# A change to a kernel

A Trainium2 kernel in raw Bass. Each change is traced through the code before it is run; then its result is given, and at the end why.

## The inputs

The reference program's inputs, by name, type and shape:

~~~text
x: float32 [8, 512, 256]
ctx_768: float32 [8, 1024, 192]
L0_xattn_w_q: float32 [256, 1024]
L0_xattn_w_kv: float32 [192, 2048]
L0_xattn_w_out: float32 [1024, 256]
L0_xattn_b_out: float32 [256]
L0_ffn_Wr: float32 [256, 8]
L0_ffn_br: float32 [8]
L0_ffn_W1: float32 [8, 256, 256]
L0_ffn_b1: float32 [8, 256]
L0_ffn_W2: float32 [8, 256, 256]
L0_ffn_b2: float32 [8, 256]
L1_xattn_q_w: float32 [256, 256]
L1_xattn_q_b: float32 [256]
L1_xattn_k_w: float32 [256, 192]
L1_xattn_k_b: float32 [256]
L1_xattn_v_w: float32 [256, 192]
L1_xattn_v_b: float32 [256]
L1_xattn_o_w: float32 [256, 256]
L1_xattn_o_b: float32 [256]
L1_ffn_W_in: float32 [256, 1024]
L1_ffn_b_in: float32 [1024]
L1_ffn_W_out: float32 [1024, 256]
L1_ffn_b_out: float32 [256]
~~~

## The kernel

This version passes the check below. Parts that the changes do not touch are left out, as marked.

~~~python
from contextlib import ExitStack
import concourse.bass as bass
from concourse import mybir
F32 = mybir.dt.float32
F32R = mybir.dt.float32r
I32 = mybir.dt.int32
U32 = mybir.dt.uint32
ALU = mybir.AluOpType
ACT = mybir.ActivationFunctionType
AX = mybir.AxisListType
P = 128
B, NQ, D = 8, 512, 256
NK, DC = 1024, 192
DC1 = DC - P
QT = NQ // P
KT = NK // P
DCH = D // P
EPS = 1e-5
H0, HD0 = 16, 64
NP = H0 // 2
SCALE0 = HD0 ** -0.5
# ... lines 22 to 25 left out
H1, HD1 = 16, 16
NG, GH = 4, 4
QD = 32
JQ = D // HD1
SCALE1 = HD1 ** -0.5
FF = 1024
FFT = FF // P
MAGIC = 12582912.0
TINY = 1e-8
GBLK = B * QT
# ... lines 36 to 45 left out
def normalise_rows(nc, dve, xb, stats, mv, veps, rstd, xn, s_ln, s_rstd, b, count):
# ... lines 47 to 55 left out
    for qt in range(QT):
        nc.vector.tensor_scalar(xn[:, qt, :], xb[qt], mv[:, qt, 0:1], rstd[:, qt:qt + 1],
                                ALU.subtract, ALU.mult).then_inc(s_ln, 1)
def first_attention(nc, x_sb, ident, ones, mhalf, d):
    with ExitStack() as ctx:
# ... lines 61 to 64 left out
        def sem(name):
            return ctx.enter_context(nc.semaphore("a0_" + name))
        ctxT = sb("ctxT", [P, 2, NK])
        wv = sb("wv", [P, 2, H0 * HD0])
        wq = sb("wq", [P, 2, DCH, P])
        wk = sb("wk", [P, 2, 2, P])
        wout = sb("wout", [P, NP, D])
        bout = sb("bout", [P, D])
# ... lines 73 to 78 left out
        v_all = sb("v_all", [P, KT, H0 * HD0])
        v_pair = sb("v_pair", [P, 2, KT, P])
        k_hh = sb("k_hh", [P, 2, 2, NK], F32R)
        k_lm = sb("k_lm", [P, 2, 2, NK], F32R)
# ... lines 83 to 91 left out
        ps_t = [psum(f"t{i}", [P, 2, NQ]) for i in range(2)]
        ps_m = psum("m", [P, 2, 512])
# ... lines 94 to 99 stand in the diff
        s_vp = [sem("v_pair0"), sem("v_pair1")]
        s_ln = sem("ln_steps")
# ... lines 102 to 120 left out
        s_sel = sem("selectors")
# ... lines 122 to 125 left out
        s_out = sem("out_projected")
        s_x = sem("x_updated")
# ... lines 128 to 142 stand in the diff
                             ).then_inc(s_w[u], 16)
                sp.dma_start(wk[:, u, 0, :], d["wk"][bass.ds(col, 1), 0:P, :].rearrange("a k n -> k (a n)")
                             ).then_inc(s_w[u], 16)
                sp.dma_start(wk[0:DC1, u, 1, :],
                             d["wk"][bass.ds(col, 1), P:DC, :].rearrange("a k n -> k (a n)")
                             ).then_inc(s_w[u], 16)
            def load_next(nx):
# ... lines 150 to 152 left out
                sp.dma_start(v_pair[:, nx.set], v_all[:, :, bass.ds(nx.p * P, P)]).then_inc(s_vp[nx.set], 16)
            def load_batch(b):
                sp.dma_start(ctxT[:, 0, :], d["ctxT"][bass.ds(b, 1), 0:P, :].rearrange("a k n -> k (a n)")
                             ).then_inc(s_ctx, 16)
                sp.dma_start(ctxT[0:DC1, 1, :],
                             d["ctxT"][bass.ds(b, 1), P:DC, :].rearrange("a k n -> k (a n)")
                             ).then_inc(s_ctx, 16)
                load_w(pair(b, 0), 0)
            def batch(b, last):
                sp.wait_ge(s_va, KT // 2 * (b + 1))
                sp.wait_ge(s_vd, KT // 2 * (b + 1))
                sp.dma_start(v_pair[:, 0], v_all[:, :, 0:P]).then_inc(s_vp[0], 16)
                load_next(pair(b, 1))
                with sp.Fori(0, NP // 2 - 1) as h:
                    load_next(pair_in_loop(b, h, 1))
                    load_next(pair_in_loop(b, h, 2))
                if not last:
# ... lines 170 to 175 stand in the diff
        @block.tensor
        def _(pe):
            def turn_queries(b):
                pe.wait_ge(s_ln, 14 * (b + 1))
                for c in range(DCH):
                    for qt in range(QT):
                        mm = pe.transpose(ps_m[:, c, qt * P:(qt + 1) * P], xn[:, qt, c * P:(c + 1) * P],
                                          ident[:])
                mm.then_inc(s_tr, 1)
            def project(pr, before):
                pe.wait_ge(s_w[pr.set], 48 * pr.loads)
                u = pr.set
                for n in range(2):
                    keys = slice(n * 512, (n + 1) * 512)
                    pe.matmul(ps_m[:, n, :], wk[:, u, 0, :], ctxT[:, 0, keys], start=True, stop=False)
                    pe.matmul(ps_m[:, n, :], wk[0:DC1, u, 1, :], ctxT[0:DC1, 1, keys],
# ... lines 192 to 196 left out
            def max_scores(pr, c):
# ... lines 198 to 206 left out
                pe.matmul(ps_m[:, n, :], q_hl[0:HD0, u, hd, qt * P:(qt + 1) * P],
                          k_hh[0:HD0, u, hd, n * 512:(n + 1) * 512], start=True, stop=True).then_inc(s_mx, 1)
            def max_rows(pr):
                pe.wait_ge(s_mcol, pr.g + 1)
                pe.wait_ge(s_lo, 4 * pr.g + 4)
                for qt in range(QT):
                    mm = pe.matmul(ps_x[HD0:HD0 + 2, qt * P:(qt + 1) * P], mcol[:, pr.set, qt, :],
                                   ident[:], start=True, stop=True)
                mm.then_inc(s_mrow, 1)
            def scores(pr, t, among=None):
# ... lines 217 to 227 left out
                for hd in range(2):
                    if t == 0:
                        pe.wait_ge(s_mkept, 2 * pr.g + 1 + hd)
                    mm = pe.matmul(ps_t[t % 2][:, hd, :], k_lm[0:HD0 + 2, u, hd, keys],
                                   q_hm[0:HD0 + 2, u, hd, :], start=False, stop=True)
                mm.then_inc(s_qk, 1)
            def probs_v(pr, t):
                pe.wait_ge(s_exp, KT * pr.g + t + 1)
                for hd in range(2):
                    mm = pe.matmul(ps_o[hd * HD0:(hd + 1) * HD0, :],
                                   v_pair[:, pr.set, t, hd * HD0:(hd + 1) * HD0], prob[:, t % RING, hd, :],
                                   start=(t == 0), stop=(t == KT - 1))
                mm.then_inc(s_pv, 1)
            def denominators(pr):
                pe.wait_ge(s_acc, (KT - 1) * (pr.g + 2))
                for hd in range(2):
                    mm = pe.matmul(ps_x[hd * HD0:(hd + 1) * HD0, :], ones[:, 0:HD0],
# ... lines 245 to 275 left out
            def project_v(b, t):
                if t >= 2:
                    pe.wait_ge(s_va if t % 2 == 0 else s_vd, KT // 2 * b + t // 2)
                for n in range(2):
                    cols = slice(n * 512, (n + 1) * 512)
                    pe.matmul(ps_t[t % 2][:, n, :], ctxT[:, 0, t * P:(t + 1) * P], wv[:, 0, cols],
                              start=True, stop=False)
                    mm = pe.matmul(ps_t[t % 2][:, n, :], ctxT[0:DC1, 1, t * P:(t + 1) * P],
                                   wv[0:DC1, 1, cols], start=False, stop=True)
                mm.then_inc(s_vps, 1)
            def project_out(b):
                pe.wait_ge(s_ot, NP * (b + 1))
                for qt in range(QT):
                    for hp in range(NP):
                        mm = pe.matmul(out_banks[qt][:, 0:D], oT[:, hp, qt * P:(qt + 1) * P],
                                       wout[:, hp, :], start=(hp == 0), stop=(hp == NP - 1))
                    mm.then_inc(s_out, 1)
                pe.wait_ge(s_x, QT * (b + 1))
            def batch(b, last):
# ... lines 295 to 297 left out
                with pe.Fori(0, NP // 2 - 1) as h:
                    for u in range(2):
                        attend(pair_in_loop(b, h, u), pair_in_loop(b, h, u - 1), pair_in_loop(b, h, u + 1))
                if last:
# ... lines 302 to 309 left out
                            denominators(pair(b, NP - 1))
                        project_v(b + 1, t)
# ... lines 312 to 324 stand in the diff
                    max_scores(first, 2 * t - 2)
                    max_scores(first, 2 * t - 1)
# ... lines 327 to 332 stand in the diff
        @block.scalar
        def _(act):
# ... lines 335 to 340 left out
            def split_high(nx):
                u = nx.set
                act.wait_ge(s_kq, 3 * nx.g + 2)
                for hd in range(2):
                    rows = slice(hd * HD0, (hd + 1) * HD0)
                    nc.scalar.copy(k_hh[rows, u, hd, :], ps_m[rows, :, :].rearrange("p a n -> p (a n)")).then_inc(s_hi, 1)
                act.wait_ge(s_kq, 3 * nx.g + 3)
                for hd in range(2):
                    nc.scalar.copy(q_hl[0:HD0, u, hd, :], ps_x[hd * HD0:(hd + 1) * HD0, :]).then_inc(s_hi, 1)
            def stack_k_high(nx, hd):
                u = nx.set
                act.wait_ge(s_hi, 8 * nx.g + 1 + hd)
                nc.scalar.copy(k_hh[(1 - hd) * HD0:(2 - hd) * HD0, u, hd, :],
                               k_hh[hd * HD0:(hd + 1) * HD0, u, hd, :]).then_inc(s_hi, 1)
            def stack_q_high(nx, hd):
                u = nx.set
                act.wait_ge(s_hi, 8 * nx.g + 3 + hd)
                nc.scalar.copy(q_hm[0:HD0, u, hd, :], q_hl[0:HD0, u, hd, :]).then_inc(s_hi, 1)
            def keep_max_rows(nx):
                act.wait_ge(s_mrow, nx.g + 1)
                for hd in range(2):
                    nc.scalar.copy(q_hm[HD0:HD0 + 2, nx.set, hd, :], ps_x[HD0:HD0 + 2, :]).then_inc(s_mkept, 1)
            def attend(pr, nx, turned=None):
                for t in range(KT):
# ... lines 365 to 367 left out
                    if t == 0 and turned is not None:
                        keep_turned(turned)
# ... lines 370 to 377 left out
            def keep_turned(b):
                act.wait_ge(s_tr, b + 1)
                nc.scalar.copy(xnT[:], ps_m[:]).then_inc(s_xnT, 1)
            def keep_v(b, t):
                act.wait_ge(s_vps, KT * b + t + 1)
                nc.scalar.copy(v_all[:, t, :], ps_t[0][:].rearrange("p a n -> p (a n)")).then_inc(s_va, 1)
            def batch(b, last):
                attend(pair(b, 0), pair(b, 1))
                with act.Fori(0, NP // 2 - 1) as h:
                    for u in range(2):
                        attend(pair_in_loop(b, h, u), pair_in_loop(b, h, u + 1))
                if last:
                    attend(pair(b, NP - 1), None)
                else:
                    attend(pair(b, NP - 1), pair(b + 1, 0), turned=b + 1)
                    act.wait_ge(s_vp[0], 16 * (NP // 2) * (b + 1))
# ... lines 394 to 399 stand in the diff
            for hd in (1, 0):
                stack_k_high(first, hd)
# ... lines 402 to 406 left out
            with act.Fori(0, B - 1) as b:
# ... lines 408 to 410 left out
        def _(dve):
            def rows_of(b):
                return [x_sb[:, bass.ds(b * QT + qt, 1), :].rearrange("p a f -> p (a f)") for qt in range(QT)]
            def split_low(nx):
                u = nx.set
                for hd in range(2):
                    dve.wait_ge(s_hi, 8 * nx.g + 1 + hd)
                    rows = slice(hd * HD0, (hd + 1) * HD0)
                    nc.vector.tensor_tensor(k_lm[0:HD0, u, hd, :],
                                            ps_m[rows, :, :].rearrange("p a n -> p (a n)"),
                                            k_hh[rows, u, hd, :], ALU.subtract).then_inc(s_lo, 1)
                for hd in range(2):
                    dve.wait_ge(s_hi, 8 * nx.g + 3 + hd)
                    nc.vector.tensor_tensor(q_hl[HD0:P, u, hd, :], ps_x[hd * HD0:(hd + 1) * HD0, :],
                                            q_hl[0:HD0, u, hd, :], ALU.subtract).then_inc(s_lo, 1)
# ... lines 426 to 437 left out
            def normalise(pr):
# ... lines 439 to 442 left out
                nc.vector.tensor_tensor(oT[:, pr.p, :] if isinstance(pr.p, int) else
                                        oT[:, bass.ds(pr.p, 1), :].rearrange("p a n -> p (a n)"),
                                        o_raw[:], recip[:], ALU.mult).then_inc(s_ot, 1)
# ... lines 446 to 454 left out
            def keep_v(b, t):
                dve.wait_ge(s_vps, KT * b + t + 1)
                nc.vector.tensor_copy(v_all[:, t, :], ps_t[1][:].rearrange("p a n -> p (a n)")
                                      ).then_inc(s_vd, 1)
            def batch(b, last):
                if not last:
# ... lines 461 to 464 left out
                with dve.Fori(0, NP // 2 - 1) as h:
                    attend(pair_in_loop(b, h, -1), pair_in_loop(b, h, 1))
                    attend(pair_in_loop(b, h, 0), pair_in_loop(b, h, 2))
                attend(pair(b, NP - 2), None if last else pair(b + 1, 0))
                keep_o(pair(b, NP - 1))
                if not last:
# ... lines 471 to 474 left out
                if not last:
# ... lines 476 to 479 left out
                for qt in range(QT):
# ... lines 481 to 492 stand in the diff
            for t in range(KT):
# ... lines 494 to 497 left out
                    take_max(first, 2 * t - 1)
# ... lines 499 to 504 stand in the diff
        @block.gpsimd
        def _(pool):
            def rstd_of(b):
                pool.wait_ge(s_ln, 14 * b + 10)
                nc.gpsimd.tensor_tensor(rstd[:], veps[:], mhalf[:, 0:QT], ALU.pow).then_inc(s_rstd, 1)
            def add_bias(b):
                pool.wait_ge(s_ln, 14 * b + 14)
                xb = x_sb[:, bass.ds(b * QT, QT), :]
                nc.gpsimd.tensor_tensor(xb, xb, bout[:].unsqueeze(1).to_broadcast([P, QT, D]),
# ... lines 514 to 524 left out
            def batch(b, last):
                if not last:
                    rstd_of(b + 1)
                    add_bias(b + 1)
                with pool.Fori(0, NP // 2) as h:
# ... lines 530 to 537 stand in the diff
            batch(B - 1, True)
def experts(nc, x_sb, ident, mhalf, d):
    with ExitStack() as ctx:
# ... lines 541 to 544 left out
        def sem(name):
            return ctx.enter_context(nc.semaphore("e_" + name))
# ... lines 547 to 574 left out
        s_const = sem("const")
        s_x8 = sem("x8")
        s_rt = sem("route_dve")
# ... lines 578 to 589 left out
        s_x = sem("x_updated")
        block = ctx.enter_context(nc.Block())
        @block.sync
        def _(sp):
            sp.dma_start(wr[:], d["wr"].rearrange("(c k) n -> k c n", k=P)).then_inc(s_const, 16)
            sp.dma_start(br[:], d["br"]).then_inc(s_const, 16)
            sp.dma_start(x8[:], x_sb[0:1, 0:GBLK:QT, :]).then_inc(s_x8, 16)
            sp.wait_ge(s_rt, 8)
            sp.dma_start(chosen_row[:], chosen[:]).then_inc(s_row, 16)
# ... lines 599 to 605 stand in the diff
                        one = bass.ds(e, 1)
                        sp.dma_start(w1[:, u, k], d["w1"][one].rearrange("e (c k) n -> k (e c) n", k=P)
# ... lines 608 to 615 left out
        def _(pe):
            pe.wait_ge(s_rt, 4)
            for c in range(DCH):
                mm = pe.transpose(ps_y[:, 0, c * B:(c + 1) * B], xn8[:, c * P:(c + 1) * P], ident[0:B, 0:B])
            mm.then_inc(s_re, 1)
            pe.wait_ge(s_rt, 5)
            pe.wait_ge(s_const, 32)
# ... lines 623 to 637 stand in the diff
                    pe.wait_ge(s_w[u], 128 * (i + 1))
                    for k in range(2):
                        for ft in range(FT):
                            n = 2 * k + ft
                            pe.wait_ge(s_g, 4 * b + n - 1 if n > 0 else 4 * b)
                            for c in range(DCH):
                                mm = pe.matmul(ps_h[:, ft, :], w1[:, u, k, c, ft * P:(ft + 1) * P],
# ... lines 645 to 663 stand in the diff
                        act.wait_ge(s_h, 4 * b + n + 1)
                        if n == 0:
                            act.wait_ge(s_y, QT * b)
# ... lines 667 to 672 stand in the diff
            nc.vector.bn_stats(st8[:], x8[:]).then_inc(s_rt, 1)
            dve.wait_ge(s_rt, 1)
            nc.vector.bn_aggr(mv8[:], st8[:]).then_inc(s_rt, 1)
            dve.wait_ge(s_rt, 2)
            nc.vector.tensor_scalar(ve8[:], mv8[:, 1:2], EPS, None, ALU.add).then_inc(s_rt, 1)
            dve.wait_ge(s_rp, 1)
            nc.vector.tensor_scalar(xn8[:], x8[:], mv8[:, 0:1], rs8[:], ALU.subtract, ALU.mult).then_inc(s_rt, 1)
            dve.wait_ge(s_re, 1)
            nc.vector.tensor_copy(x8T[:], ps_y[:, 0, 0:DCH * B].rearrange("p (c b) -> p c b", c=DCH)
                                  ).then_inc(s_rt, 1)
            dve.wait_ge(s_re, 2)
            dve.wait_ge(s_const, 32)
            nc.vector.tensor_tensor(logits[:], ps_y[0:B, 1, 0:NE], br[:], ALU.add).then_inc(s_rt, 1)
            dve.wait_ge(s_rt, 6)
# ... lines 687 to 697 stand in the diff
                        dve.wait_ge(s_bt, 3 * (b + 1))
# ... lines 699 to 714 stand in the diff
                    nc.gpsimd.tensor_tensor(bias[:], b2[:, u, 0, :], b2[:, u, 1, :], ALU.add).then_inc(s_bt, 1)
                    pool.wait_ge(s_bt, 3 * b + 1)
                    nc.gpsimd.tensor_tensor(bias[:], bias[:], mhalf[:, 0:1].to_broadcast([P, D]), ALU.mult
                                            ).then_inc(s_bt, 1)
                    pool.wait_ge(s_bt, 3 * b + 2)
# ... lines 720 to 725 stand in the diff
            return ctx.enter_context(nc.sbuf_tensor("a1_" + name, shape, dt))
        def psum(name, shape):
            return ctx.enter_context(nc.psum_tensor("a1_" + name, shape, F32))
        def sem(name):
            return ctx.enter_context(nc.semaphore("a1_" + name))
        RB = 4
        ctxT = sb("ctxT", [P, 2, NK])
        wqp = sb("wqp", [P, DCH, NG, P])
        wvp = sb("wvp", [P, 2, NG, P])
        wv = sb("wv", [P, 2, D])
# ... lines 736 to 746 left out
        v_all = sb("v_all", [P, KT, H1, QD])
        vh = sb("vh", [P, 2, NK], F32R)
        vl = sb("vl", [P, 2, NK], F32R)
        qh = sb("qh", [P, 2, NQ], F32R)
        ql = sb("ql", [P, 2, NQ], F32R)
        vs = sb("vs", [P, 2, GH, NK], F32R)
        qs = sb("qs", [P, 2, GH, NQ], F32R)
        prob = sb("prob", [P, RB, GH, NQ])
        o_rows = sb("o_rows", [P, JQ, QD])
# ... lines 756 to 758 left out
        mhalfs = sb("mhalves", [P, 2, QT, GH, 2])
        mcol = sb("mcol", [P, 2, QT, GH])
# ... lines 761 to 765 left out
        s_const = sem("const")
# ... lines 767 to 774 left out
        s_kq = sem("vq_projected")
        s_hi = sem("vq_split_hi")
# ... lines 777 to 782 stand in the diff
        s_mrow = sem("max_rows")
        s_mkept = sem("max_rows_kept")
# ... lines 785 to 793 left out
        s_x = sem("x_updated")
        s_xs = sem("x_stored")
        NCONST = 10
        CMB = 2 * QT * GH
        STACK = 6 * GH * 16
        block = ctx.enter_context(nc.Block())
        @block.sync
        def _(sp):
            for t, a in ((wqp, "q1_wp"), ):
                sp.dma_start(t[:], d[a].rearrange("(c k) g n -> k c g n", k=P)).then_inc(s_const, 16)
            sp.dma_start(wvp[:, 0], d["v1_wp"][0:P]).then_inc(s_const, 16)
            sp.dma_start(wvp[0:DC1, 1], d["v1_wp"][P:DC]).then_inc(s_const, 16)
            sp.dma_start(wv[:, 0], d["v1_w"][0:P]).then_inc(s_const, 16)
            sp.dma_start(wv[0:DC1, 1], d["v1_w"][P:DC]).then_inc(s_const, 16)
            for t, a in ((bqp, "q1_b"), (bvp, "v1_bp"), (bv, "v1_b"), (bo, "o1_b")):
                sp.dma_start(t[:], d[a]).then_inc(s_const, 16)
            sp.dma_start(wo[:], d["o1_w"].rearrange("(c p) n -> p c n", p=P)).then_inc(s_const, 16)
            def stack(G, n, u, first=False):
# ... lines 812 to 815 left out
                for h in range(GH):
                    rows = slice(QD * h, QD * (h + 1))
                    for dst, src in ((0, vh), (1, vh), (2, vl)):
                        sp.dma_start(vs[QD * dst:QD * (dst + 1), u, h, :].bitcast(F32),
                                     src[rows, u, :].bitcast(F32)).then_inc(s_st[u], 16)
                    for dst, src in ((0, qh), (1, ql), (2, qh)):
                        sp.dma_start(qs[QD * dst:QD * (dst + 1), u, h, :].bitcast(F32),
                                     src[rows, u, :].bitcast(F32)).then_inc(s_st[u], 16)
            def load_context(b):
                sp.dma_start(ctxT[:, 0, :], d["ctxT"][bass.ds(b, 1), 0:P, :].rearrange("a k n -> k (a n)")
                             ).then_inc(s_ctx, 16)
                sp.dma_start(ctxT[0:DC1, 1, :],
                             d["ctxT"][bass.ds(b, 1), P:DC, :].rearrange("a k n -> k (a n)")
                             ).then_inc(s_ctx, 16)
            def batch(b, left):
# ... lines 831 to 839 left out
                sp.wait_ge(s_x, QT * (b + 1))
                sp.dma_start(x_dram.rearrange("(t p) f -> p t f", p=P)[:, bass.ds(b * QT, QT), :],
                             x_sb[:, bass.ds(b * QT, QT), :]).then_inc(s_xs, 16)
# ... lines 843 to 845 left out
            with sp.Fori(0, B - 2) as b:
# ... lines 847 to 851 left out
        def _(pe):
            def turn_queries(b, c):
                pe.wait_ge(s_ln, 14 * (b + 1))
                for qt in range(QT):
                    mm = pe.transpose(ps_x[:, qt * P:(qt + 1) * P], xn[:, qt, c * P:(c + 1) * P], ident[:])
                mm.then_inc(s_tr, 1)
            def project(G, n, c, between=None):
                if c > 0:
                    pe.wait_ge(s_lo, 3 * G + c)
                if c < 2:
# ... lines 862 to 865 left out
                    pe.matmul(ps_x[:], wvp[0:DC1, 1, n, :], ctxT[0:DC1, 1, keys],
# ... lines 867 to 872 left out
            def max_scores(G, u, c):
                qt, h, k = c // (2 * GH), c // 2 % GH, c % 2
# ... lines 875 to 878 left out
                rows = slice(QD * h, QD * (h + 1))
                pe.matmul(ps_m[:, k, :], qh[rows, u, qt * P:(qt + 1) * P], vh[rows, u, k * 512:(k + 1) * 512],
                          start=True, stop=True).then_inc(s_mx, 1)
            def max_rows(G, u):
                pe.wait_ge(s_mc, G + 1)
                for qt in range(QT):
                    mm = pe.matmul(ps_x[3 * QD:3 * QD + GH, qt * P:(qt + 1) * P], mcol[:, u, qt, :], ident[:],
                                   start=True, stop=True)
                mm.then_inc(s_mrow, 1)
            def scores(G, u, t, j):
# ... lines 889 to 893 left out
                for h in range(2):
                    mm = pe.matmul(ps_t[j][:, h, :], vs[:, u, 2 * j + h, keys], qs[:, u, 2 * j + h, :],
                                   start=True, stop=True)
                mm.then_inc(s_qk, 1)
            def probs_v(G, n, t):
                pe.wait_ge(s_exp, 2 * KT * G + 2 * t + 2)
                for h in range(GH):
                    mm = pe.matmul(ps_o[QD * h:QD * (h + 1), :], v_all[:, t, GH * n + h, :],
# ... lines 902 to 938 left out
            def project_v(b, t):
# ... lines 940 to 942 left out
                pe.matmul(o, ctxT[:, 0, t * P:(t + 1) * P], wv[:, 0, :], start=True, stop=False)
                pe.matmul(o, ctxT[0:DC1, 1, t * P:(t + 1) * P], wv[0:DC1, 1, :],
                          start=False, stop=True).then_inc(s_vps, 1)
            def turn_outputs(b):
                for n in range(NG):
                    pe.wait_ge(s_on, NG * b + n + 1)
                    for c in range(DCH):
                        mm = pe.transpose(ps_m[:, c, n * P:(n + 1) * P], o_n[:, n, c * P:(c + 1) * P], ident[:])
                mm.then_inc(s_otr, 1)
            def batch(b, left):
# ... lines 953 to 964 left out
                for qt in range(QT):
                    for c in range(DCH):
                        mm = pe.matmul(out_banks[qt][:, 0:D], oT[:, c, qt * P:(qt + 1) * P],
                                       wo[:, c, :], start=(c == 0), stop=(c == DCH - 1))
# ... lines 969 to 982 stand in the diff
                for c in range(3):
                    project(n, n, c)
            for t in range(KT):
                project_v(0, t)
                for c in range(CMB * t // KT, CMB * (t + 1) // KT):
# ... lines 988 to 993 stand in the diff
            batch(B - 1, 0)
        @block.scalar
        def _(act):
# ... lines 997 to 1007 left out
            def keep_turned(b, c):
                act.wait_ge(s_tr, DCH * b + c + 1)
                nc.scalar.copy(xnT[:, c, :].rearrange("p (j r) -> p r j", j=JQ),
                               ps_x[:].rearrange("p (r j) -> p r j", j=JQ)).then_inc(s_xnT, 1)
            def keep_max_rows(G, u):
                act.wait_ge(s_mrow, G + 1)
                for j in range(2):
                    nc.scalar.copy(qs[3 * QD:3 * QD + GH, u, 2 * j:2 * j + 2, :],
                                   ps_x[3 * QD:3 * QD + GH, :].unsqueeze(1).to_broadcast([GH, 2, NQ])
                                   ).then_inc(s_mkept, 1)
            def attend(b, n, left):
# ... lines 1019 to 1022 left out
                for t in range(KT):
                    exps(G, t, 0)
                    exps(G, t, 1)
                    if ahead and n == 2 and t in (0, 2):
                        keep_turned(b + 1, t // 2)
# ... lines 1028 to 1031 left out
            def batch(b, left):
                for n in range(NG):
# ... lines 1034 to 1046 stand in the diff
            batch(B - 2, 1)
            batch(B - 1, 0)
        @block.vector
        def _(dve):
            def rows_of(b):
                return [x_sb[:, bass.ds(b * QT + qt, 1), :].rearrange("p a f -> p (a f)") for qt in range(QT)]
# ... lines 1053 to 1059 left out
            def take_max(G, u, c):
                qt, h, k = c // (2 * GH), c // 2 % GH, c % 2
# ... lines 1062 to 1072 left out
            def divide(G, n):
                dve.wait_ge(s_oraw, G + 1)
                nc.vector.reciprocal(recip[:], o_rows[:, :, HD1]).then_inc(s_rec, 1)
                dve.wait_ge(s_rec, G + 1)
                nc.vector.tensor_tensor(o_n[:, n, :].rearrange("p (j f) -> p j f", j=JQ), o_rows[:, :, 0:HD1],
                                        recip[:].unsqueeze(2).to_broadcast([P, JQ, HD1]), ALU.mult
# ... lines 1079 to 1096 left out
            def keep_v(b, t):
                dve.wait_ge(s_vps, KT * b + t + 1)
                nc.vector.tensor_tensor(v_all[:, t, :, 0:HD1],
                                        ps_t[t % 2][:, t // 2 % 2, 0:D].rearrange("p (h f) -> p h f", h=H1),
                                        bv[:].rearrange("p (h f) -> p h f", h=H1), ALU.add).then_inc(s_vk, 1)
            def normalise_batch(b):
                normalise_rows(nc, dve, rows_of(b), stats, mv, veps, rstd, xn, s_ln, s_rstd, b, b + 1)
            def batch(b, left):
# ... lines 1105 to 1108 left out
                if left:
                    for t in range(KT):
                        keep_v(b + 1, t)
                        if left == 2 and t == 3:
                            dve.wait_ge(s_tr, DCH * (b + 2))
                            normalise_batch(b + 2)
                dve.wait_ge(s_bias, b + 1)
                xb = rows_of(b)
# ... lines 1117 to 1133 stand in the diff
            for t in range(KT):
                keep_v(0, t)
# ... lines 1136 to 1139 left out
            normalise_batch(1)
            with dve.Fori(0, B - 2) as b:
                batch(b, 2)
            batch(B - 2, 1)
# ... lines 1144 to 1149 stand in the diff
                nc.gpsimd.tensor_tensor(rstd[:], veps[:], mhalf[:, 0:QT], ALU.pow).then_inc(s_rstd, 1)
                pool.wait_ge(s_ln, 14 * b + 14)
                xb = x_sb[:, bass.ds(b * QT, QT), :]
                nc.gpsimd.tensor_tensor(xb, xb, bo[:].unsqueeze(1).to_broadcast([P, QT, D]),
                                        ALU.add).then_inc(s_bias, 1)
def round_clipped(nc, dve, out, in_, scale, least, most, sem, before):
    nc.vector.tensor_scalar(out, in_, scale, least, ALU.mult, ALU.max).then_inc(sem, 1)
# ... lines 1157 to 1160 left out
def quantised_layer(nc, ident, ones, mhalf, d, x_dram, out):
    x_view = x_dram.rearrange("(t p) f -> p t f", p=P)
    out_view = out.rearrange("(t p) f -> p t f", p=P)
    with ExitStack() as ctx:
# ... lines 1165 to 1168 left out
        def sem(name):
            return ctx.enter_context(nc.semaphore("f_" + name))
        hid = sb("hid", [P, FFT, B * NQ])
        wout = sb("wout", [P, FFT, D])
        bin_ = sb("b_in", [P, FFT])
        bout = sb("b_out", [P, D])
# ... lines 1175 to 1183 left out
        amax = {k: [sb(f"amax_{k}{n}", s) for n, s in enumerate(([P, 1], [1, 1], [1, 1], [P, 1], [P, 1], [P, 1]))]
                for k in "xh"}
        def whole_amax(block, key, cols, steps, turned):
            part, row, low, every, scale, inv = amax[key]
            @block.tensor
            def _(pe):
                pe.wait_ge(steps, 1)
                pe.transpose(ps_a[0:1, 0:P], part[:], ident[:]).then_inc(turned, 1)
# ... lines 1192 to 1194 left out
            def _(dve):
                nc.vector.tensor_reduce(part[:], cols[:], AX.X, ALU.max).then_inc(steps, 1)
# ... lines 1197 to 1205 left out
                nc.vector.tensor_scalar(scale[:], every[:], 32767.0, None, ALU.mult).then_inc(steps, 1)
                dve.wait_ge(steps, 6)
                nc.vector.reciprocal(inv[:], scale[:]).then_inc(steps, 1)
                if key == "x":
                    dve.wait_ge(steps, 7)
                    nc.vector.tensor_scalar(h_scale[:], win_inv[:], inv[:], None, ALU.mult).then_inc(steps, 1)
        with ExitStack() as ab:
            win = sb("win", [P, DCH, FF], to=ab)
            xnT = sb("xnT", [P, DCH, B * NQ], to=ab)
            with ExitStack() as a:
# ... lines 1216 to 1235 left out
                with nc.Block() as block:
                    @block.sync
                    def _(sp):
                        sp.dma_start(winT[:], d["winT"].rearrange("(t p) k -> p t k", p=P)).then_inc(s_win, 16)
                        sp.dma_start(wout[:], d["wout2"].rearrange("(t p) n -> p t n", p=P)).then_inc(s_wout, 16)
                        sp.dma_start(bin_[:], d["b_in"]).then_inc(s_wout, 16)
                        sp.dma_start(bout[:], d["b_out2"]).then_inc(s_wout, 16)
                        with sp.Fori(0, B // 2) as i:
                            for u in range(2):
                                b = 2 * i + u
                                sp.wait_ge(s_ln, 28 * i + 14 * u)
                                sp.dma_start(xt[:, u], x_view[:, bass.ds(b * QT, QT), :]).then_inc(s_xl[u], 16)
                        sp.wait_ge(s_wout, 48)
                    @block.tensor
                    def _(pe):
                        for r in range(2):
                            pe.wait_ge(s_wq, 15)
                            pe.wait_ge(s_wk, r)
                            for c in range(DCH):
                                for t in range(4):
                                    mm = pe.transpose(ps_w[:, c, t * P:(t + 1) * P],
                                                      winT[:, 4 * r + t, c * P:(c + 1) * P], ident[:])
                            mm.then_inc(s_wt, 1)
                        with pe.Fori(0, B) as b:
                            pe.wait_ge(s_ln, 14 * (b + 1))
                            pe.wait_ge(s_xnT, b)
                            for c in range(DCH):
                                for qt in range(QT):
                                    mm = pe.transpose(ps_tr[:, c, qt * P:(qt + 1) * P],
                                                      xn[:, qt, c * P:(c + 1) * P], ident[:])
                            mm.then_inc(s_tr, 1)
                    @block.scalar
                    def _(act):
# ... lines 1269 to 1271 left out
                        with act.Fori(0, B) as b:
# ... lines 1273 to 1275 left out
                    def _(dve):
                        step = 0
                        for w, loaded, need, top, s, inv in ((winT, s_win, 16, win_max, win_s, win_inv),
                                                             (wout, s_wout, 48, wout_max, wout_s, wout_inv)):
# ... lines 1280 to 1287 left out
                            nc.vector.tensor_scalar(s[:], s[:], 127.0, None, ALU.mult).then_inc(s_wq, 1)
                            dve.wait_ge(s_wq, step + 4)
                            nc.vector.reciprocal(inv[:], s[:]).then_inc(s_wq, 1)
                            for t in range(FFT):
                                nc.vector.tensor_scalar(w[:, t, :], w[:, t, :], s[:, t:t + 1], -128.0,
                                                        ALU.mult, ALU.max).then_inc(s_wq, 1)
# ... lines 1294 to 1300 left out
                        for t in range(FFT):
                            nc.vector.tensor_scalar(wout[:, t, :], wout[:, t, :], wout_inv[:, t:t + 1], None,
                                                    ALU.mult).then_inc(s_wq, 1)
                        with dve.Fori(0, B // 2) as i:
# ... lines 1305 to 1315 left out
                    def _(pool):
                        with pool.Fori(0, B) as b:
# ... lines 1318 to 1327 left out
            with nc.Block() as block:
                @block.vector
                def _(dve):
# ... lines 1331 to 1340 left out
                    with dve.Fori(0, B - 1) as b:
# ... lines 1342 to 1345 left out
                def _(pe):
                    with pe.Fori(0, B) as b:
# ... lines 1348 to 1358 left out
                def _(act):
                    with act.Fori(0, B) as b:
# ... lines 1361 to 1376 left out
        with nc.Block() as block:
            @block.sync
            def _(sp):
                with sp.Fori(0, B // 2) as i:
                    for u in range(2):
                        b = 2 * i + u
                        sp.wait_ge(s_st[u], 16 * i)
                        sp.dma_start(xo[:, u], x_view[:, bass.ds(b * QT, QT), :]).then_inc(s_xl[u], 16)
# ... lines 1385 to 1387 left out
            def _(dve):
# ... lines 1389 to 1393 left out
                def finish(b, u):
                    dve.wait_ge(s_b, b + 1)
                    for qt in range(QT):
                        dve.wait_ge(s_y, QT * b + qt + 1)
                        nc.vector.scalar_tensor_tensor(xo[:, u, qt, :], ps_y[:, qt, 0:D], amax["h"][5][:],
                                                       xo[:, u, qt, :], ALU.mult, ALU.add).then_inc(s_o, 1)
                integers(0, 0)
                with dve.Fori(0, B // 2 - 1) as i:
# ... lines 1402 to 1428 left out
            def _(act):
                act.sem_inc(s_o, QT)
# ... lines 1431 to 1435 left out
def build(nc, d, out, phases=4):
    with ExitStack() as ctx:
        def sb(name, shape, to=ctx):
            return to.enter_context(nc.sbuf_tensor(name, shape, F32))
        ident = sb("ident", [P, P])
# ... lines 1441 to 1443 left out
        x_dram = nc.dram_tensor("x_between", (B * NQ, D), F32, kind="Internal").ap() if phases > 3 else out
# ... lines 1445 to 1449 left out
        with ExitStack() as resident:
            x_sb = sb("x_sb", [P, GBLK, D], resident)
# ... lines 1452 to 1508 left out
~~~

## The check

Each version is built for the chip and then run in the instruction-level simulator with its race detector on. The run must end, and the outputs must be finite and agree with the reference within bounds. A version can fail by a data race, a semaphore race, a deadlock, NaN or inf, wrong values, a read of memory that it has not written, or a refusal by the build. The simulator fills memory that was never written with NaN and refuses most reads of bytes that still belong to an earlier tile. The race detector takes semaphore waits and drains, with what follows from them, as order. Queue order serves between TensorE's matmuls and transposes, except in the row-tile case below; on another engine it does not order a compute instruction's write after an earlier compute instruction's read, whatever the distance. It also counts as data races, when nothing orders them, two engines on one PSUM bank and 32-partition quadrant, reads included; two matmuls from different row tiles of one tiling mode into one bank and quadrant; and two Pool instructions in which different Q7 cores both read or both write the same 16 partitions, the cores being counted from each operand's start partition. A wait on an engine's compute instruction covers its earlier compute instructions. Most reads of SBUF or PSUM bytes last written under another tensor's name are refused, padding included.

## Change 1, to the kernel above

~~~diff
--- before.py
+++ after.py
@@ -94,6 +94,8 @@
         ps_o = psum("o", [P, NQ])
         ps_x = psum("x", [P, NQ])
         out_banks = [ps_o[:], ps_x[:], ps_m[:, 0, :], ps_m[:, 1, :]]
+        s_first = sem("ident_and_first_x")
+        s_wv = sem("wv_loaded")
         s_const = sem("const")
         s_ctx = sem("ctx_loaded")
         s_w = [sem("w_loaded0"), sem("w_loaded1")]
@@ -128,15 +130,9 @@
         block = ctx.enter_context(nc.Block())
         @block.sync
         def _(sp):
-            sp.dma_start(ident[:], d["ident"]).then_inc(s_const, 16)
-            for b in range(B):
-                sp.dma_start(x_sb[:, b * QT:(b + 1) * QT, :],
-                             d["x"].rearrange("(t p) f -> p t f", p=P)[:, b * QT:(b + 1) * QT, :]
-                             ).then_inc(s_const, 16)
-            sp.dma_start(wv[:, 0, :], d["wv"][0:P, :]).then_inc(s_const, 16)
-            sp.dma_start(wv[0:DC1, 1, :], d["wv"][P:DC, :]).then_inc(s_const, 16)
-            sp.dma_start(wout[:], d["wout"].rearrange("(h p) f -> p h f", p=P)).then_inc(s_const, 16)
-            sp.dma_start(bout[:], d["bout"]).then_inc(s_const, 16)
+            x_view = d["x"].rearrange("(t p) f -> p t f", p=P)
+            sp.dma_start(x_sb[:, 0:QT, :], x_view[:, 0:QT, :]).then_inc(s_first, 16)
+            sp.dma_start(ident[:], d["ident"]).then_inc(s_first, 16)
             def load_w(pr, col):
                 u = pr.set
                 sp.dma_start(wq[:, u], d["wq"][bass.ds(col, 1)].rearrange("a (c k) n -> k (a c) n", k=P)
@@ -170,6 +166,13 @@
                     sp.wait_ge(s_kq, 3 * NP * (b + 1))
                     load_batch(b + 1)
             load_batch(0)
+            sp.dma_start(wv[:, 0, :], d["wv"][0:P, :]).then_inc(s_wv, 16)
+            sp.dma_start(wv[0:DC1, 1, :], d["wv"][P:DC, :]).then_inc(s_wv, 16)
+            sp.dma_start(bout[:], d["bout"]).then_inc(s_const, 16)
+            for b in range(1, B):
+                sp.dma_start(x_sb[:, b * QT:(b + 1) * QT, :], x_view[:, b * QT:(b + 1) * QT, :]
+                             ).then_inc(s_const, 16)
+            sp.dma_start(wout[:], d["wout"].rearrange("(h p) f -> p h f", p=P)).then_inc(s_const, 16)
             with sp.Fori(0, B - 1) as b:
                 batch(b, False)
             batch(B - 1, True)
@@ -312,13 +315,13 @@
                 project_out(b)
             pe.sem_inc(s_pv, KT)
             pe.sem_inc(s_den, 2)
-            pe.wait_ge(s_const, 16 * (B + 5))
-            pe.wait_ge(s_sel, 4)
+            pe.wait_ge(s_first, 32)
             turn_queries(0)
             pe.wait_ge(s_xnT, 1)
             pe.wait_ge(s_ctx, 32)
             first = pair(0, 0)
             project(first, None)
+            pe.wait_ge(s_wv, 32)
             for t in range(KT):
                 project_v(0, t)
                 if t >= 1:
@@ -327,6 +330,8 @@
             max_scores(first, MS - 2)
             max_scores(first, MS - 1)
             max_rows(first)
+            pe.wait_ge(s_const, 16 * (B + 1))
+            pe.wait_ge(s_sel, 4)
             with pe.Fori(0, B - 1) as b:
                 batch(b, False)
             batch(B - 1, True)
@@ -394,6 +399,12 @@
                     act.wait_ge(s_vp[1], 16 * (NP // 2) * (b + 1))
                     for t in range(0, KT, 2):
                         keep_v(b + 1, t)
+            act.wait_ge(s_first, 32)
+            for hd in range(2):
+                for u in range(2):
+                    nc.scalar.mul(k_lm[HD0:HD0 + 2, u, hd, :],
+                                  ident[HD0:HD0 + 2, HD0 + hd:HD0 + hd + 1].to_broadcast([2, NK]), -1.0
+                                  ).then_inc(s_sel, 1)
             keep_turned(0)
             first = pair(0, 0)
             split_high(first)
@@ -481,12 +492,7 @@
                     dve.wait_ge(s_out, QT * b + qt + 1)
                     nc.vector.tensor_tensor(xb[qt], out_banks[qt][:, 0:D], xb[qt],
                                             ALU.add).then_inc(s_x, 1)
-            dve.wait_ge(s_const, 16 * (B + 5))
-            for hd in range(2):
-                for u in range(2):
-                    nc.vector.tensor_scalar(k_lm[HD0:HD0 + 2, u, hd, :],
-                                            ident[HD0:HD0 + 2, HD0 + hd:HD0 + hd + 1].to_broadcast([2, NK]),
-                                            -1.0, None, ALU.mult).then_inc(s_sel, 1)
+            dve.wait_ge(s_first, 32)
             normalise_rows(nc, dve, rows_of(0), stats, mv, veps, rstd, xn, s_ln, s_rstd, 0, 1)
             first = pair(0, 0)
             split_low(first)
@@ -499,6 +505,7 @@
             take_max(first, MS - 2)
             take_max(first, MS - 1)
             join_max(first)
+            dve.wait_ge(s_const, 16 * (B + 1))
             with dve.Fori(0, B - 1) as b:
                 batch(b, False)
             batch(B - 1, True)
@@ -530,8 +537,8 @@
                     for u in range(2):
                         add_probs(b * NP + 2 * h + u, u)
             pool.sem_inc(s_acc, KT - 1)
-            pool.wait_ge(s_const, 16 * (B + 5))
             rstd_of(0)
+            pool.wait_ge(s_const, 16 * (B + 1))
             add_bias(0)
             with pool.Fori(0, B - 1) as b:
                 batch(b, False)
@@ -599,7 +606,7 @@
             sp.wait_ge(s_row, 16)
             with sp.Fori(0, B // 2) as i:
                 for u in range(2):
-                    sp.wait_ge(s_x, QT * (2 * i + u - 2) + 2 * QT)
+                    sp.wait_ge(s_x, QT * (2 * i + u))
                     for k in range(2):
                         e = sp.value_load(chosen_row[0:1, bass.ds((2 * i + u) * 8 + k, 1)],
                                           min_val=0, max_val=NE - 1)
@@ -623,15 +630,14 @@
             for c in range(DCH):
                 mm = pe.matmul(ps_y[0:B, 1, 0:NE], x8T[:, c, :], wr[:, c, :], start=(c == 0), stop=(c == DCH - 1))
             mm.then_inc(s_re, 1)
-            with pe.Fori(0, B) as b:
+            def turn_rows(b):
                 pe.wait_ge(s_ln, 14 * (b + 1))
                 pe.wait_ge(s_xnT, b)
                 for c in range(DCH):
                     for qt in range(QT):
                         mm = pe.transpose(ps_tr[:, c, qt * P:(qt + 1) * P], xn[:, qt, c * P:(c + 1) * P], ident[:])
                 mm.then_inc(s_tr, 1)
-            pe.wait_ge(s_rt, 8)
-            with pe.Fori(0, B // 2) as i:
+            def two_batches(i, last):
                 for u in range(2):
                     b = 2 * i + u
                     pe.wait_ge(s_xnT, b + 1)
@@ -645,19 +651,27 @@
                                                xnT[:, c, bass.ds(b * NQ, NQ)],
                                                start=(c == 0), stop=(c == DCH - 1))
                             mm.then_inc(s_h, 1)
+                    if not (last and u):
+                        turn_rows(b + 1)
                     pe.wait_ge(s_g, 4 * (b + 1))
-                    pe.wait_ge(s_x, QT * b)
+                    pe.wait_ge(s_x, QT * (b + 1))
                     for qt in range(QT):
                         for n in range(4):
                             mm = pe.matmul(ps_y[:, qt, 0:D], hT[:, n // 2, n % 2, qt * P:(qt + 1) * P],
                                            w2[:, u, n // 2, n % 2, :], start=(n == 0), stop=(n == 3))
                         mm.then_inc(s_y, 1)
+            pe.sem_inc(s_x, QT)
+            turn_rows(0)
+            pe.wait_ge(s_rt, 8)
+            with pe.Fori(0, B // 2 - 1) as i:
+                two_batches(i, False)
+            two_batches(B // 2 - 1, True)
         @block.scalar
         def _(act):
-            with act.Fori(0, B) as b:
+            def keep_turned(b):
                 act.wait_ge(s_tr, b + 1)
                 nc.scalar.copy(xnT[:, :, bass.ds(b * NQ, NQ)], ps_tr[:]).then_inc(s_xnT, 1)
-            with act.Fori(0, B // 2) as i:
+            def two_batches(i, last):
                 for u in range(2):
                     b = 2 * i + u
                     for n in range(4):
@@ -667,6 +681,12 @@
                             act.wait_ge(s_w[u], 128 * (i + 1))
                         nc.scalar.activation(hT[:, n // 2, n % 2, :], ps_h[:, n % 2, :], ACT.Gelu,
                                              bias=b1[:, u, n // 2, n % 2:n % 2 + 1]).then_inc(s_g, 1)
+                    if not (last and u):
+                        keep_turned(b + 1)
+            keep_turned(0)
+            with act.Fori(0, B // 2 - 1) as i:
+                two_batches(i, False)
+            two_batches(B // 2 - 1, True)
         @block.vector
         def _(dve):
             dve.wait_ge(s_x8, 16)
@@ -687,11 +707,11 @@
             nc.vector.max(top[:], logits[:]).then_inc(s_rt, 1)
             dve.wait_ge(s_rt, 7)
             nc.vector.max_index(chosen[:], top[:], logits[:]).then_inc(s_rt, 1)
-            with dve.Fori(0, B) as b:
+            def normalise_batch(b):
                 xb = [x_sb[:, bass.ds(b * QT + qt, 1), :].rearrange("p a f -> p (a f)") for qt in range(QT)]
                 dve.wait_ge(s_tr, b)
                 normalise_rows(nc, dve, xb, stats, mv, veps, rstd, xn, s_ln, s_rstd, b, b + 1)
-            with dve.Fori(0, B) as b:
+            def update(b):
                 for qt in range(QT):
                     dve.wait_ge(s_y, QT * b + qt + 1)
                     if qt == 0:
@@ -699,16 +719,23 @@
                     xq = x_sb[:, bass.ds(b * QT + qt, 1), :].rearrange("p a f -> p (a f)")
                     nc.vector.scalar_tensor_tensor(xq, ps_y[:, qt, 0:D], 0.5, xq, ALU.mult, ALU.add
                                                    ).then_inc(s_x, 1)
+            normalise_batch(0)
+            with dve.Fori(0, B - 1) as b:
+                normalise_batch(b + 1)
+                update(b)
+            update(B - 1)
         @block.gpsimd
         def _(pool):
             pool.wait_ge(s_rt, 3)
             nc.gpsimd.tensor_tensor(rs8[:], ve8[:], mhalf[0:B, 0:1], ALU.pow).then_inc(s_rp, 1)
-            with pool.Fori(0, B) as b:
+            def rstd_of(b):
                 pool.wait_ge(s_ln, 14 * b + 10)
                 nc.gpsimd.tensor_tensor(rstd[:], veps[:], mhalf[:, 0:QT], ALU.pow).then_inc(s_rstd, 1)
-            with pool.Fori(0, B // 2) as i:
+            def two_batches(i, last):
                 for u in range(2):
                     b = 2 * i + u
+                    if not (last and u):
+                        rstd_of(b + 1)
                     pool.wait_ge(s_w[u], 128 * (i + 1))
                     pool.wait_ge(s_ln, 14 * (b + 1))
                     pool.wait_ge(s_bt, 3 * b)
@@ -720,6 +747,10 @@
                     xb = x_sb[:, bass.ds(b * QT, QT), :]
                     nc.gpsimd.tensor_tensor(xb, xb, bias[:].unsqueeze(1).to_broadcast([P, QT, D]),
                                             ALU.subtract).then_inc(s_bt, 1)
+            rstd_of(0)
+            with pool.Fori(0, B // 2 - 1) as i:
+                two_batches(i, False)
+            two_batches(B // 2 - 1, True)
 def second_attention(nc, x_sb, ident, mhalf, d, x_dram):
     with ExitStack() as ctx:
         def sb(name, shape, dt=F32):
@@ -777,6 +808,7 @@
         s_lo = sem("vq_split_lo")
         s_st = [sem("stacked0"), sem("stacked1")]
         s_sel = sem("selectors")
+        s_fill = sem("fills")
         s_mx = sem("max_scores")
         s_max = sem("max_taken")
         s_mc = sem("max_combined")
@@ -969,14 +1001,13 @@
                     mm.then_inc(s_out, 1)
                 pe.wait_ge(s_x, QT * (b + 1))
             pe.sem_inc(s_pv, KT)
-            pe.wait_ge(s_const, 16 * NCONST)
-            pe.wait_ge(s_sel, 2 * GH + 5)
             for c in range(DCH):
                 if c:
                     pe.wait_ge(s_xnT, c)
                 turn_queries(0, c)
             pe.wait_ge(s_xnT, DCH)
             pe.wait_ge(s_ctx, 32)
+            pe.wait_ge(s_const, 16 * NCONST)
             for n in range(2):
                 if n:
                     pe.wait_ge(s_lo, 3)
@@ -988,6 +1019,8 @@
                     max_scores(0, 0, c)
             pe.wait_ge(s_lo, 6)
             max_rows(0, 0)
+            pe.wait_ge(s_sel, 2 * GH)
+            pe.wait_ge(s_fill, 4)
             with pe.Fori(0, B - 2) as b:
                 batch(b, 2)
             batch(B - 2, 1)
@@ -1034,13 +1067,18 @@
                     attend(b, n, left)
                 act.wait_ge(s_otr, b + 1)
                 nc.scalar.copy(oT[:], ps_m[:]).then_inc(s_ot, 1)
-            act.wait_ge(s_const, 16 * NCONST)
-            act.wait_ge(s_sel, 2 * GH + 5)
+            for u in range(2):
+                for h in range(GH):
+                    nc.scalar.mul(vs[3 * QD:P, u, h, :],
+                                  ident[3 * QD:P, 3 * QD + h:3 * QD + h + 1].to_broadcast([QD, NK]), -1.0
+                                  ).then_inc(s_sel, 1)
             for c in range(DCH):
                 keep_turned(0, c)
+            act.wait_ge(s_const, 16 * NCONST)
             for n in range(2):
                 for c in range(3):
                     split_high(n, n, c)
+            act.wait_ge(s_fill, 4)
             keep_max_rows(0, 0)
             with act.Fori(0, B - 2) as b:
                 batch(b, 2)
@@ -1117,17 +1155,8 @@
                 for qt in range(QT):
                     dve.wait_ge(s_out, QT * b + qt + 1)
                     nc.vector.tensor_tensor(xb[qt], out_banks[qt][:, 0:D], xb[qt], ALU.add).then_inc(s_x, 1)
+            normalise_batch(0)
             dve.wait_ge(s_const, 16 * NCONST)
-            for u in range(2):
-                nc.vector.memset(qs[3 * QD:P, u].bitcast(F32), 0.0).then_inc(s_sel, 1)
-                for h in range(GH):
-                    nc.vector.tensor_scalar(vs[3 * QD:P, u, h, :],
-                                            ident[3 * QD:P, 3 * QD + h:3 * QD + h + 1].to_broadcast([QD, NK]),
-                                            -1.0, None, ALU.mult).then_inc(s_sel, 1)
-            nc.vector.memset(v_all[:, :, :, HD1:QD], 0.0).then_inc(s_sel, 1)
-            dve.wait_ge(s_sel, 2 * GH + 3)
-            nc.vector.memset(v_all[:, :, :, HD1:HD1 + 1], 1.0).then_inc(s_sel, 2)
-            normalise_batch(0)
             for n in range(2):
                 for c in range(3):
                     split_low(n, n, c)
@@ -1144,6 +1173,12 @@
             batch(B - 1, 0)
         @block.gpsimd
         def _(pool):
+            fills = [(qs[3 * QD:P, 0].bitcast(F32), 0.0), (qs[3 * QD:P, 1].bitcast(F32), 0.0),
+                     (v_all[:, :, :, HD1:QD], 0.0), (v_all[:, :, :, HD1:HD1 + 1], 1.0)]
+            for n, (part, value) in enumerate(fills):
+                if n:
+                    pool.wait_ge(s_fill, n)
+                nc.gpsimd.memset(part, value).then_inc(s_fill, 1)
             pool.wait_ge(s_const, 16 * NCONST)
             with pool.Fori(0, B) as b:
                 pool.wait_ge(s_ln, 14 * b + 10)
~~~

### Trace

Step 1. Hunks in order.
- First attention: adds `s_first` and `s_wv`. The x, ident, wv, bout and wout loads move and are split over three semaphores.
- PE: the `s_const` and `s_sel` waits move to just before the batches; `s_first` and `s_wv` guard the prologue.
- Act writes the `k_lm` selector rows 64:66; DVE no longer does. DVE and Pool wait for `s_const` later.
- Experts: SP's wait is rewritten. PE adds `pe.sem_inc(s_x, QT)`, waits `QT * (b + 1)`, and puts `turn_rows(b + 1)` between the hidden matmuls and the `ps_y` matmuls. Act, DVE and Pool are interleaved likewise (`ps_tr`, `xn`, `xnT`, `rstd`, `x_sb`).
- Second attention: adds `s_fill`. Act writes `vs` rows 96:128, Pool fills `qs` rows 96:128 and `v_all` columns 16:32, and `s_const` waits move later.

Step 2. First-phase load counts. `s_first` gets two DMAs, 32. `s_wv` gets two, 32. `s_const` gets bout, seven x blocks and wout: 9 * 16 = 144 = `16 * (B + 1)`. Every wait asks for its full total, so no partial completion of a DMA can meet it, as the DMA page of the Trainium skill requires.

Step 3. Is any loaded buffer read too early?
- `x_sb[:, 0:QT]` is read by DVE after `dve.wait_ge(s_first, 32)`.
- ident is read by PE and by Act after their own `s_first` waits.
- wk and wq are under `s_w`; ctxT under `s_ctx`, 32. wv is first read in `project_v(0, 0)`, after `pe.wait_ge(s_wv, 32)`.
- wout is read in `project_out`, behind PE's 144.
- bout is read in `add_bias(0)`, behind Pool's 144. x batch 1 is first read in DVE's `batch(0)`, behind DVE's 144.
- `rstd_of(0)` needs veps (guarded by `s_ln` 10) and mhalf. The removed wait covered only ident, x, wv, wout and bout, so no mhalf ordering is lost. Its writer is left out.

Step 4. First-phase selectors. Act reads `ident[64:66, 64+hd]` broadcast to [2, NK] and writes `k_lm[64:66, u, hd]` in F32R, two partitions from 64. Source and output are SBUF, legal for ScalarE; -1 and 0 survive the rounding. Four increments match `pe.wait_ge(s_sel, 4)`. Does PE read those rows earlier? The prologue calls `turn_queries`, `project`, `project_v`, `max_scores` and `max_rows`; of the k tensors the printed `max_scores` reads only `k_hh`. `scores` reads `k_lm[0:66]` inside the batches. DVE's `split_low` writes rows 0:64 only. Disjoint.

Step 5. First-phase progress. PE's `turn_queries(0)` needs `s_ln` 14: DVE needs `s_rstd` from Pool, and Pool reaches `rstd_of(0)` without waiting on a DMA. Act's `keep_turned(0)` follows four independent copies. SP waits on nothing before its loads. No cycle.

Step 6. Experts, `s_x`. The old SP expression equals QT * b, and the new one does too, but the count now starts from PE's 4. For b=1 the wait for 4 passes at once: set 1 is untouched. For b=2 it needs 8 = 4 + update(0). For b=7 it needs 28 = 4 + 24, updates 0 to 5, and set 1 was last used by batch 5. Are all readers of the set finished then? Update(5) waited on `s_y` (w2, and through hT the Gelu reads of b1 and the w1 matmuls) and on `s_bt` 18 (Pool's b2 reads). They are.

Step 7. Can different increments meet one `s_x` wait? DVE's first `s_x` increment follows `dve.wait_ge(s_y, 1)`, raised by a matmul after PE's `sem_inc` in program order. So PE's 4 always lands before DVE's. PE at b=0 needs 4, its own. At b=1 it needs 8, so update(0) has read all of `ps_y`. At b=7 it needs 32 = 4 + 28. This closes both the semaphore question and reuse of the `ps_y` banks.

Step 8. Experts run by hand.
- b=0: DVE normalises 0, with `rstd_of(0)` first on Pool. PE turns 0, `s_tr`=1; Act keeps, `s_xnT`=1. PE issues the hidden matmuls and Act the Gelus. DVE's normalise(1) waits `s_tr` 1; Pool's `rstd_of(1)` precedes its bias work. PE's turn_rows(1) waits `s_ln` 28 and `s_xnT` 1. Act's keep_turned(1) follows its Gelus, whose last input precedes turn_rows(1). PE then writes `ps_y`, and update(0) follows with `s_bt` 3.
- b=3: DVE's normalise(4) waits `s_tr` 4, given by turn_rows(3) in PE's trip 2. Pool's `rstd_of(4)` comes after bias work 2, whose weights needed update(0). PE's turn_rows(4) needs `s_ln` 70. Nothing waits on a later item.
- b=7: no turn, keep or rstd on any engine; DVE ends with update(7). Totals are 8 turns, 8 keeps, 8 rstd.

Step 9. Hazards of the interleave. xn is rewritten after `s_tr` b+1, which means PE has read it, and PE had waited `s_ln` 14(b+1), so DVE's earlier stats reads are covered too. rstd is rewritten after `s_ln` 14(b+1)+10, past DVE's reads of batch b. `ps_tr` is rewritten after `s_xnT` b+1. hT: the Gelu of n=0 waits `s_y` QT*b. Pool's write to x batch b waits `s_ln` 14(b+1), and update(b) waits `s_bt` 3(b+1). PE's turn_rows writes `ps_tr`, a tensor apart from the `ps_h` that Act reads. The routing reads of `ps_y` still precede `pe.wait_ge(s_rt, 8)`.

Step 10. Second-phase fills. Pool's memsets touch SBUF only. Two start at partition 96 and two at 0, so the core assignment differs, and the GPSIMD page of the Trainium skill says consecutive Pool instructions are no barrier between cores. Each later fill has `pool.wait_ge(s_fill, n)`; the 1.0 column waits for 3 and so lands over the zeros. DVE's `keep_v` writes columns 0:16, disjoint from 16:32. The stack DMAs write `qs` and `vs` rows 0:96, disjoint from 96:128.

Step 11. Readers of the fills. Act's `keep_max_rows` writes `qs[96:100]` after `s_fill` 4. PE reads `vs`, `qs` and `v_all` in the batches, after `s_sel` 8 (2*GH increments by Act) and `s_fill` 4. The prologue's `max_scores` takes `qh` and `vh`, and `max_rows` takes mcol and ident. Lines 812 to 815 of `stack` are left out; no printed wait still asks for 13 on `s_sel`.

Step 12. Second-phase constants. turn_queries uses xn and ident, and keep_turned uses `ps_x`; neither needs constants. PE waits for 160 before `project`, Act before `split_high`, DVE before `split_low` and `keep_v`. Pool waits for 160 before `rstd` 0; DVE's normalise only waits longer, since SP's constant loads depend on nothing. On PE, `s_xnT` 1 before c=1 protects `ps_x`.

Step 13. Weighing. No printed place stays open. The riskiest new access is SP's early reload of the expert weights under the shifted `s_x`; it closes with `sp.wait_ge(s_x, QT * (2 * i + u))` together with PE's initial QT, as in steps 6 and 7. The remaining risk lies in hidden lines. The forecast is a pass.

Verdict before the run: it passes the check (chance of passing: 86 in 100).

### Result

The version passed the check.

## Why change 1 passed

A near version failed with a data race:

~~~text
RaceCondition: Serialization hazard (Pool instruction with Q7 core 0 writing SBUF partitions 96-111 then Pool instruction with Q7 core 6 writing SBUF partitions 96-111): the earlier instruction is Pool instruction #504 and engine Pool is only synchronized with Pool instructions through #502 when the current instruction issues; two Q7 cores both reading, or both writing, the same 16 SBUF partitions at the same time can corrupt data and hang the Pool engine (seen on trn2 hardware). Make the Pool engine wait for the earlier instruction's completion before it issues the current one.
Earlier instruction:
[cut]
~~~

From that version to this one:

~~~diff
--- before.py
+++ after.py
@@ -809,5 +809,5 @@
         s_st = [sem("stacked0"), sem("stacked1")]
         s_sel = sem("selectors")
-        s_vz = sem("v_zeros")
+        s_fill = sem("fills")
         s_mx = sem("max_scores")
         s_max = sem("max_taken")
@@ -1020,5 +1020,6 @@
             pe.wait_ge(s_lo, 6)
             max_rows(0, 0)
-            pe.wait_ge(s_sel, 2 * GH + 5)
+            pe.wait_ge(s_sel, 2 * GH)
+            pe.wait_ge(s_fill, 4)
             with pe.Fori(0, B - 2) as b:
                 batch(b, 2)
@@ -1078,5 +1079,5 @@
                 for c in range(3):
                     split_high(n, n, c)
-            act.wait_ge(s_sel, 2 * GH + 5)
+            act.wait_ge(s_fill, 4)
             keep_max_rows(0, 0)
             with act.Fori(0, B - 2) as b:
@@ -1173,9 +1174,10 @@
         @block.gpsimd
         def _(pool):
-            for u in range(2):
-                nc.gpsimd.memset(qs[3 * QD:P, u].bitcast(F32), 0.0).then_inc(s_sel, 1)
-            nc.gpsimd.memset(v_all[:, :, :, HD1:QD], 0.0).then_inc(s_vz, 1)
-            pool.wait_ge(s_vz, 1)
-            nc.gpsimd.memset(v_all[:, :, :, HD1:HD1 + 1], 1.0).then_inc(s_sel, 3)
+            fills = [(qs[3 * QD:P, 0].bitcast(F32), 0.0), (qs[3 * QD:P, 1].bitcast(F32), 0.0),
+                     (v_all[:, :, :, HD1:QD], 0.0), (v_all[:, :, :, HD1:HD1 + 1], 1.0)]
+            for n, (part, value) in enumerate(fills):
+                if n:
+                    pool.wait_ge(s_fill, n)
+                nc.gpsimd.memset(part, value).then_inc(s_fill, 1)
             pool.wait_ge(s_const, 16 * NCONST)
             with pool.Fori(0, B) as b:
~~~

The place that could most easily have broken is the new run of Pool memsets in the second attention. The first two fills write `qs[3 * QD:P, ...]`, which starts at partition 96, so Q7 core 0 serves 96-111. The next two write `v_all[:, :, :, ...]` from partition 0, so there core 6 serves 96-111. The bytes are disjoint, but both cores write the same 16 partitions, which the check counts as a race. The message calls this hazard one seen on trn2 hardware.

The near version issued both `qs` memsets and then the zeros of `v_all` with no wait before them; `pool.wait_ge(s_vz, 1)` came only after. Its message names core 0 then core 6 writing 96-111, with earlier instruction #504 and Pool synchronised only through #502. The pair is likely the second `qs` memset and the `v_all` zero fill.

This version makes every fill after the first wait: `pool.wait_ge(s_fill, n)` for n = 1, 2, 3, each fill adding 1. The wait for 2 separates the two core assignments; the wait for 3 keeps the 1.0 column after the zeros. PE, which reads the filled tensors, waits with `pe.wait_ge(s_fill, 4)`; Act, which writes its max rows over the zeros in `qs[96:100]`, waits with `act.wait_ge(s_fill, 4)`. The rule comes from the message; the GPSIMD page supports it in saying that consecutive Pool instructions are no barrier between cores.

The trace in hindsight. The forecast was right. Step 10 decided it: it noted "Two start at partition 96 and two at 0" and closed the core hazard with `pool.wait_ge(s_fill, n)`. Step 13 ranked the experts' weight reload as the riskiest access instead, though the near version broke at the fills. Step 3's first reader of x batch 1 and its writer of mhalf, step 4's list of `k_lm` readers and step 11's account of `stack` rest partly on left-out lines. The pass settles those doubts for the simulator only; a chip was not run.

To carry over. When fills move to Pool, compare the start partitions of neighbouring instructions: where they differ and both write the same 16 partitions through different Q7 cores, look for a completion wait between them even if the tensors are distinct.
